# A change to a kernel

A Trainium2 kernel in Tile. Each change is traced through the code before it is run; then its result is given, and at the end why.

## The inputs

From the reference program:

~~~python
kernel_name = 'mk_adaln_ffn_d1_seqx_r2_4aee00'
~~~

The reference program's inputs, by name, type and shape:

~~~text
x: float32 [4, 1024, 1024]
fside_BxSxS_0: float32 [4, 1024, 1024]
cond_512: float32 [4, 256]
L0_cond_w: float32 [1024]
L0_cond_u: float32 [1024]
L0_ffn_w_r: float32 [1024]
L0_ffn_b_r: float32 []
L0_ffn_w1: float32 [1024, 4096]
L0_ffn_b1: float32 [4096]
L0_ffn_w2: float32 [4096, 1024]
L0_ffn_b2: float32 [1024]
~~~

## The kernel

This version passes the check below. Parts that the changes do not touch are left out, as marked.

~~~python
from contextlib import ExitStack
from itertools import chain
import numpy as np
import concourse.bass as bass
import concourse.tile as tile
from concourse import bass_isa, mybir
from concourse.masks import make_identity
from concourse._compat import with_exitstack
F32 = mybir.dt.float32
F16 = mybir.dt.float16
BF16 = mybir.dt.bfloat16
I32 = mybir.dt.int32
AF = mybir.ActivationFunctionType
ALU = mybir.AluOpType
AX = mybir.AxisListType
PSUM = bass.MemoryType.PSUM
DRAM = bass.MemoryType.DRAM
B, T, C, F, TD = 4, 1024, 1024, 4096, 256
K = T // 2
P = 128
NT = T // P
NC = C // P
NF = F // P
NS = K // P
G = 2
FG = NF // G
FAST, FAST1 = 2, 3
SEVEN = (1, 2, 6, 7, 5, 4, 3)
NP = FG // 2
E30 = float(np.exp(np.float32(30.0)))
@with_exitstack
def adaln_ffn(ctx, tc, x, f, cond, cw, cu, w_r, b_r, w1, b1, w2, b2, out):
    nc = tc.nc
    V, A, PE, PL, SP = nc.vector, nc.scalar, nc.tensor, nc.gpsimd, nc.sync
    const = ctx.enter_context(tc.tile_pool(name="const", bufs=1))
    sm = ctx.enter_context(tc.tile_pool(name="sm", bufs=2))
    dram = ctx.enter_context(tc.tile_pool(name="dram", bufs=1, space=DRAM))
    wpool = ctx.enter_context(tc.tile_pool(name="wpool", bufs=4))
    early = ExitStack()
    rawp = early.enter_context(tc.tile_pool(name="rawp", bufs=3, side="right"))
    first = ExitStack()
    pp1 = first.enter_context(tc.tile_pool(name="pp1", bufs=1))
    pp2 = first.enter_context(tc.tile_pool(name="pp2", bufs=2))
    pq = first.enter_context(tc.tile_pool(name="pq", bufs=1, space=PSUM))
    x_rows = x.rearrange("b t c -> (b t) c")
    out_rows = out.rearrange("b t c -> (b t) c")
    yscr = [dram.tile([T, C], F32, name=f"yscr{b}") for b in range(B)]
    w1s = [dram.tile([P, 4096], F16, name=f"w1s{i}") for i in range(16)]
    w2s = [dram.tile([P, 4096], F16, name=f"w2s{i}") for i in range(16)]
    w1t = [dram.tile([P, 4096], F16, name=f"w1t{i}") for i in range(16)]
    w2t = [dram.tile([P, 4096], F16, name=f"w2t{i}") for i in range(16)]
    ident = const.tile([P, P], F32, name="ident")
    make_identity(nc, ident)
    ones = const.tile([P, P], F32, name="ones")
    PL.memset(ones, 1.0)
    iota = const.tile([P, K], F16, name="iota")
    PL.iota(iota, pattern=[[1, K]], base=0, channel_multiplier=0, allow_small_or_imprecise_dtypes=True)
    tok = const.tile([P, NT], F16, name="tok")
    PL.iota(tok, pattern=[[P, NT]], base=0, channel_multiplier=1, allow_small_or_imprecise_dtypes=True)
    after = const.tile([P, T], mybir.dt.int8, name="after")
# ... lines 61 to 64 left out
    behind = const.tile([P, NT], F32, name="behind")
    PL.iota(behind, pattern=[[-P, NT]], base=T - 1, channel_multiplier=-1, allow_small_or_imprecise_dtypes=True)
    one = const.tile([P, 1], F16, name="one")
    PL.memset(one, 1.0)
    ngd = const.tile([P, 2], F32, name="ngd")
    PL.memset(ngd[:, 0:1], -1e-8)
    PL.memset(ngd[:, 1:2], 1e-8)
    junk_a = const.tile([P, T], BF16, name="junk_a")
    junk_v = const.tile([P, K], BF16, name="junk_v")
    cols = const.tile([P, NF + 2 * NC], F32, name="cols")
# ... lines 75 to 77 left out
    small = pp1.tile([NF + 2 * NC, P], F32, name="small")
    cnd = pp1.tile([P, B * TD // P], F32, name="cnd")
    own = const.tile([P, B], F32, name="own")
    wr_b = const.tile([P, C], F32, name="wr_b")
    b2_b = const.tile([P, C], F32, name="b2_b")
    br_b = const.tile([P, 1], F32, name="br_b")
    def small_inputs():
        A.dma_start(out=small[0:NF, :], in_=b1.rearrange("(a p) -> a p", p=P))
        A.dma_start(out=small[NF : NF + NC, :], in_=cw.rearrange("(a p) -> a p", p=P))
        A.dma_start(out=small[NF + NC : NF + 2 * NC, :], in_=cu.rearrange("(a p) -> a p", p=P))
        A.dma_start(out=cnd, in_=cond.rearrange("b (q t) -> (b q) t", t=B * TD // P))
        PL.affine_select(own, ones[:, 0:B], pattern=[[-P // B, B]], compare_op=ALU.is_ge, fill=0.0, base=0, channel_multiplier=1)
        PL.affine_select(own, own, pattern=[[P // B, B]], compare_op=ALU.is_gt, fill=0.0, base=P // B, channel_multiplier=-1)
    def wide_inputs():
        SP.dma_start(out=wr_b, in_=w_r.rearrange("(o c) -> o c", o=1).to_broadcast([P, C]))
        SP.dma_start(out=br_b, in_=b_r.rearrange("(o c) -> o c", o=1).to_broadcast([P, 1]))
    def step(gen):
        return next(gen, "end") if gen is not None else "end"
    def pow2_scale(dst, src, name, room=0):
        t = sm.tile([P, 1], I32, name=f"pw_t{name}", tag="pw_t")
        e = sm.tile([P, 2], I32, name=f"pw_e{name}", tag="pw_e")
        V.tensor_scalar(t, src.bitcast(I32), 23, None, ALU.logical_shift_right)
        V.tensor_scalar(t, t, 1, None, ALU.add)
        V.tensor_scalar(t, t, 1, None, ALU.logical_shift_right)
        V.tensor_scalar(e[:, 0:1], t, -1, 205 - room, ALU.mult, ALU.add)
        V.tensor_scalar(e[:, 1:2], t, 49 + room, None, ALU.add)
        V.tensor_scalar(dst.bitcast(I32), e, 23, None, ALU.logical_shift_left)
    def sum_all(dst, src):
        r = sm.tile([P, 1], F32, name="sa_r")
        V.tensor_reduce(r, src, AX.X, ALU.add)
        ps = pm.tile([P, 1], F32, name="sa_ps", tag="pm")
        PE.matmul(ps, ones, r, start=True, stop=True)
        V.tensor_copy(dst, ps)
    dec = const.tile([P, B, NC], F32, name="dec")
    gain = const.tile([P, B, NC], F32, name="gain")
    start = const.tile([P, B, NC], F32, name="start")
    ngc = const.tile([P, B], F32, name="ngc")
    b1n = const.tile([P, 1], F32, name="b1n")
    sums = []
    def first_sums():
        r = sm.tile([P, 2], F32, name="sa_r2", bufs=1)
        for i, (_, src) in enumerate(sums):
            V.tensor_reduce(r[:, i : i + 1], src, AX.X, ALU.add)
        yield
        ps = pq.tile([P, 2], F32, name="sa_ps2", tag="kps0")
        PE.matmul(ps, ones, r, start=True, stop=True)
        for i, (dst, _) in enumerate(sums):
            V.tensor_copy(dst, ps[:, i : i + 1])
    def decays():
        psm = pq.tile([P, NF + 2 * NC], F32, name="psm", tag="num")
        PE.transpose(psm, small, ident[0 : NF + 2 * NC, 0 : NF + 2 * NC])
        V.tensor_copy(cols, psm)
        part = const.tile([P, 1], F32, name="part")
        V.tensor_reduce(part, cnd, AX.X, ALU.add)
        V.tensor_scalar(own, own, part, None, ALU.mult)
        dw = const.tile([P, NC], F32, name="dw")
        A.activation(dw, wc, AF.Exp)
        A.activation(dw, dw, AF.Exp, scale=-1.0)
        yield
        csum = pq.tile([P, B], F32, name="csum", tag="den", bufs=2)
        PE.matmul(csum, ones, own, start=True, stop=True)
        tf = const.tile([P, B], F32, name="tf")
        A.activation(tf, csum, AF.Tanh, scale=0.5)
        dsc = const.tile([P, B], F32, name="dsc")
        V.tensor_scalar(dsc, tf, 0.25, 0.75, ALU.mult, ALU.add)
        for b in range(B):
            V.tensor_scalar(dec[:, b, :], dw, dsc[:, b : b + 1], None, ALU.mult)
            if b == 0:
                yield
        V.tensor_scalar(tf, tf, 0.5, 0.5, ALU.mult, ALU.add)
        V.tensor_scalar(ngc, tf, -0.1, -0.4, ALU.mult, ALU.add)
        b1s = sm.tile([P, 1], F32, name="b1s", bufs=1)
        A.activation(junk_a[:, 0:NF], b1c, AF.Square, accum_out=b1s)
        yield
        sums.append((b1n, b1s))
    def gains():
        d, c = dec.rearrange("p b n -> p (b n)"), gain.rearrange("p b n -> p (b n)")
        dn = sm.tile([P, B * NC], F32, name="dn", bufs=1)
        V.tensor_scalar(dn, d, 1.0, -1.0, ALU.subtract, ALU.mult)
        V.scalar_tensor_tensor(c, d, 1.0, dn, ALU.add, ALU.mult)
        V.tensor_scalar(c, c, 2.0**-40, None, ALU.max)
        V.reciprocal(dn, c)
        V.tensor_tensor(start.rearrange("p b n -> p (b n)"), d, dn, ALU.mult)
    w1r = w1.rearrange("(kc p) (i c) -> i p kc c", p=P, c=2 * P)
    w2r = w2.rearrange("(i a p) (h c) -> h i p a c", p=P, a=4, h=2)
    frob = [[const.tile([P, 1], F32, name=f"frob{k}{g}") for g in range(G)] for k in range(2)]
    wsc = [[const.tile([P, 2], F32, name=f"wsc{k}{g}") for g in range(G)] for k in range(2)]
    NCH = 16 // G
    def wload(k, i, name, q=SP, pool=None):
        raw = (pool or rawp).tile([P, 2048], F32, name=f"{name}{k}_{i}", tag="big" if pool else "raw")
        if k == 0:
            q.dma_start(out=raw.rearrange("p (a c) -> p a c", a=8), in_=w1r[i])
        else:
            q.dma_start(out=raw.rearrange("p (a c) -> p a c", a=4), in_=w2r[i % 2, i // 2])
        return raw
    def weight_stats(k, g):
        st = const.tile([P, NCH], F32, name=f"st{k}{g}")
        raws = [wload(k, g * NCH, "raws")]
        for i in range(NCH):
            yield
            if i + 1 < NCH:
                raws.append(wload(k, g * NCH + i + 1, "raws"))
            A.activation(raws[i], raws[i], AF.Square, accum_out=st[:, i : i + 1])
        yield
        if k + g == 0:
            sums.append((frob[k][g], st))
        else:
            sum_all(frob[k][g], st)
        yield
        pow2_scale(wsc[k][g], frob[k][g], f"w{k}{g}", room=1)
    def pin(ins):
        tc.keep_in_program_order(ins)
    state = [dict() for _ in range(B)]
    def cond_tile(b, ct):
        st = state[b]
        if ct == 0:
            st["scp"] = sm.tile([P, NT, NC // 2], F32, name="scp")
            st["sqp"] = sm.tile([P, NC], F32, name="sqp")
        even = ct % 2 == 0
        cs2 = slice(ct // 2 * 2 * P, (ct // 2 + 1) * 2 * P)
        cs = slice(ct * P, (ct + 1) * P)
        db_ = dec[:, b, ct : ct + 1].to_broadcast([P, T])
        v = {}
        def pair(t):
            return t.rearrange("p n a c -> p n (a c)")
        def load():
            v["fk"] = cp2.tile([P, NT, P], F32, name="fk", tag="fk")
            SP.dma_start(out=v["fk"], in_=f[b].rearrange("(n p) c -> p n c", p=P)[:, :, cs])
            if even:
                st["xs"] = cp2.tile([P, NT, 2, P], F32, name="xs")
                SP.dma_start(out=pair(st["xs"]), in_=x[b].rearrange("(n p) c -> p n c", p=P)[:, :, cs2])
            v["xs"] = st["xs"]
            v["y"] = v["xs"][:, :, ct % 2, :]
        def s0():
            v["kps"] = kps = pc.tile([P, T], F32, name="kps", tag="pc")
            for n in range(NT):
                PE.transpose(kps[:, n * P : (n + 1) * P], v["fk"][:, n, :], ident)
        def exps():
            v["ek"] = cp1.tile([P, T], F32, name="ek")
            v["eu"] = cp1.tile([P, T], F32, name="eu")
            pin(A.activation(v["ek"], v["kps"], AF.Exp))
            pin(A.activation(v["eu"], v["kps"], AF.Exp, bias=uc[:, ct : ct + 1]))
        def s1():
            V.tensor_scalar(v["ek"], v["ek"], E30, gain[:, b, ct : ct + 1], ALU.min, ALU.mult)
            v["ekv"] = cp1.tile([P, T], F32, name="ekv")
            V.tensor_tensor(v["ekv"], v["ek"], v["kps"], ALU.mult)
            v["euv"] = cp1.tile([P, T], F32, name="euv")
            V.scalar_tensor_tensor(v["euv"], v["eu"], E30, v["kps"], ALU.min, ALU.mult)
            if even:
                SP.dma_start(out=out[b].rearrange("(n p) c -> p n c", p=P)[:, :, cs2], in_=pair(v["xs"]))
        def fore(to, src):
            v[to] = z = cp1.tile([P, T], F32, name=to)
            V.tensor_tensor_scan(z, db_, v[src], 0.0, ALU.mult, ALU.add)
            v["z" + to] = z0 = sm.tile([P, 1], F32, name="z0", bufs=4)
            V.tensor_scalar(z0, z[:, T - 1 : T], start[:, b, ct : ct + 1], None, ALU.mult)
        def back(to):
            z = v[to]
            V.tensor_tensor_scan(z[:, ::-1], db_, z[:, ::-1], v["z" + to], ALU.mult, ALU.add)
        def s2():
            fore("df", "ek")
            fore("nf", "ekv")
        def s3():
            back("nf")
        def s4():
            back("df")
            df = v["df"]
            V.scalar_tensor_tensor(df, v["eu"], E30, df, ALU.min, ALU.add)
        def relu():
            v["r0"] = r0 = cp1.tile([P, T], F32, name="r0")
            pin(A.activation(r0, v["df"], AF.Relu, bias=ngd[:, 0:1]))
        def ln():
            pin(A.activation(v["r0"], v["r0"], AF.Ln, bias=ngd[:, 1:2]))
        def recip():
            r0 = v["r0"]
            pin(A.activation(r0, r0, AF.Exp, scale=-1.0))
        def s4b():
            V.tensor_tensor(v["nf"], v["nf"], v["euv"], ALU.add)
        def s5():
            df, nf, r0 = v["df"], v["nf"], v["r0"]
            V.scalar_tensor_tensor(df, df, 1e-8, r0, ALU.max, ALU.mult)
            V.scalar_tensor_tensor(nf, nf, ngc[:, b : b + 1], r0, ALU.mult, ALU.mult)
            V.scalar_tensor_tensor(nf, df, 2.0, nf, ALU.subtract, ALU.mult)
        def s6():
            v["qps"] = qps = pc.tile([P, NT, P], F32, name="qps", tag="pc")
            for n in range(NT):
                PE.transpose(qps[:, n, :], v["nf"][:, n * P : (n + 1) * P], ident)
            A.activation(v["y"], v["y"], AF.Tanh, scale=0.5)
        def s7():
            y = v["y"]
            V.scalar_tensor_tensor(y, y, 1.0, v["qps"], ALU.add, ALU.mult)
            if not even:
                y2 = pair(v["xs"])
                for n in range(NT):
                    V.scalar_tensor_tensor(
                        junk_v[:, n % 2 * 2 * P : (n % 2 + 1) * 2 * P], y2[:, n, :], 1.0, wr_b[:, cs2], ALU.mult, ALU.mult,
                        accum_out=st["scp"][:, n, ct // 2 : ct // 2 + 1],
                    )
            A.activation(junk_a[:, 0:T].rearrange("p (n c) -> p n c", c=P), y, AF.Square, accum_out=st["sqp"][:, ct : ct + 1])
        def s8():
            if not even:
                SP.dma_start(out=yscr[b].rearrange("(n p) c -> p n c", p=P)[:, :, cs2], in_=pair(v["xs"]))
        v.update(load=load, s0=s0, exps=exps, s1=s1, s2=s2, s3=s3, s4=s4, relu=relu, ln=ln, recip=recip, s4b=s4b, s5=s5, s6=s6, s7=s7, s8=s8)
        return v
    def cond_steps(b):
        tiles = [cond_tile(b, ct) for ct in range(NC)]
# ... lines 283 to 298 left out
        for i in range(NC + 1):
            t = tiles[i] if i < NC else None
            p = tiles[i - 1] if i else None
            if t:
                if i + 1 < NC:
                    tiles[i + 1]["load"]()
                t["s1"]()
                yield
            if p:
                p["s5"]()
            yield
            if p:
                p["s6"]()
            if t:
                t["s2"]()
                yield
                t["s4"]()
                yield
                t["s3"]()
            if p:
                p["s7"]()
            yield
            if p:
                p["s8"]()
            if t:
                t["s4b"]()
                exps(t, tiles[i + 1] if i + 1 < NC else None)
                yield
    def first_tile(ct):
        b = 0
        st = state[0]
        cs = slice(ct * P, (ct + 1) * P)
        d = dec[:, 0, ct : ct + 1]
        db_ = d.to_broadcast([P, T])
        v = {}
        def scores(count):
            for _ in range(min(count, len(st["todo"]))):
                y, w, acc = st["todo"].pop(0)
                at = len(st["todo"]) % 2 * 2 * P
                V.scalar_tensor_tensor(junk_v[:, at : at + y.shape[-1]], y, 1.0, w, ALU.mult, ALU.mult, accum_out=acc)
        def load():
            v["fk"] = pp2.tile([P, NT, P], F32, name="fk0")
            (A if ct == 1 else SP).dma_start(out=v["fk"], in_=f[b].rearrange("(n p) c -> p n c", p=P)[:, :, cs])
        def loadx():
            v["xs"] = pp2.tile([P, NT, P], F32, name="xs0", bufs=3)
            (A if ct < 2 else SP).dma_start(out=v["xs"], in_=x[b].rearrange("(n p) c -> p n c", p=P)[:, :, cs])
        def s0():
            v["kps"] = kps = pq.tile([P, T], F32, name="kps0")
            for n in range(NT):
                PE.transpose(kps[:, n * P : (n + 1) * P], v["fk"][:, n, :], ident)
            v["ek"] = pp2.tile([P, T], F32, name="ek0")
            A.activation(v["ek"], kps, AF.Exp)
            if ct == 0:
                V.tensor_scalar(v["ek"], v["ek"], E30, None, ALU.min)
        def s0b():
            v["eu"] = pp2.tile([P, T], F32, name="eu0")
            A.activation(v["eu"], v["kps"], AF.Exp, bias=uc[:, ct : ct + 1])
            if ct % 2 == 0:
                st["y"] = pp2.tile([P, NT, 2, P], F32, name="y0", bufs=3)
            v["pair"] = st["y"].rearrange("p n a c -> p n (a c)")
            v["y"] = st["y"][:, :, ct % 2, :]
            A.activation(v["y"], v["xs"], AF.Tanh, scale=0.5)
            if ct > 1:
                PL.tensor_scalar(v["ek"], v["ek"], E30, None, ALU.min)
                PL.tensor_scalar(v["eu"], v["eu"], E30, None, ALU.min)
        def scan2(fw, bw, src):
            v[fw] = pp2.tile([P, T], F32, name=fw + "0")
            V.tensor_tensor_scan(v[fw], db_, v[src], 0.0, ALU.mult, ALU.add)
            v[bw] = pp2.tile([P, T + 1], F32, name=bw + "0")
            V.memset(v[bw][:, T : T + 1], 0.0)
            V.tensor_tensor_scan(v[bw][:, 0:T][:, ::-1], db_, v[src][:, ::-1], 0.0, ALU.mult, ALU.add)
        def sums(name, fw, bw, last):
            v[name] = ps = pq.tile([P, NT, P], F32, name=name, bufs=2 if name == "den" else 1)
            for n in range(NT):
                sl = slice(n * P, (n + 1) * P)
                PE.matmul(ps[:, n, :], v[fw][:, sl], ident, start=True, stop=False)
                PE.matmul(ps[:, n, :], v[bw][:, n * P + 1 : (n + 1) * P + 1], v["dg"], start=False, stop=False)
                PE.matmul(ps[:, n, :], v[last][:, sl], ident, start=False, stop=True)
        def s1():
            v["ekv"] = pp1.tile([P, T], F32, name="ekv0")
            if ct == 1:
                V.tensor_scalar(v["ek"], v["ek"], E30, None, ALU.min)
            V.tensor_tensor(v["ekv"], v["ek"], v["kps"], ALU.mult)
            if ct < 2:
                V.tensor_scalar(v["eu"], v["eu"], E30, None, ALU.min)
            v["euv"] = pp2.tile([P, T], F32, name="euv0")
            V.tensor_tensor(v["euv"], v["eu"], v["kps"], ALU.mult)
            SP.dma_start(out=out[b].rearrange("(n p) c -> p n c", p=P)[:, :, cs], in_=v["xs"])
        def s2():
            v["dg"] = dg = pp2.tile([P, P], F32, name="dg0")
            V.tensor_scalar(dg, ident, d, None, ALU.mult)
            scan2("df", "bb", "ek")
            scan2("nf", "nb", "ekv")
            sums("den", "df", "bb", "eu")
        def s2b():
            sums("num", "nf", "nb", "euv")
        def s3():
            v["r0"] = r0 = pp1.tile([P, NT, P], F32, name="r00")
            A.preload_act_table_set("natural_log_exp_and_others")
            A.activation(r0, v["den"], AF.Relu, bias=ngd[:, 0:1])
            A.activation(r0, r0, AF.Ln, bias=ngd[:, 1:2])
            A.activation(r0, r0, AF.Exp, scale=-1.0)
        def s4():
            r0 = v["r0"]
            v["e"] = e = pp1.tile([P, NT, P], F32, name="e0")
            V.scalar_tensor_tensor(e, v["den"], 1e-8, r0, ALU.max, ALU.mult)
            scores(2)
        def s4b():
            r0, y, e = v["r0"], v["y"], v["e"]
            V.scalar_tensor_tensor(r0, v["num"], ngc[:, b : b + 1], r0, ALU.mult, ALU.mult)
            scores(1)
            V.scalar_tensor_tensor(e, e, 2.0, r0, ALU.subtract, ALU.mult)
            scores(1)
            V.scalar_tensor_tensor(y, y, 1.0, e, ALU.add, ALU.mult)
            SP.dma_start(out=yscr[b].rearrange("(n p) c -> p n c", p=P)[:, :, cs], in_=y)
        def s5():
            y, ws = v["y"], cs
            col = ct // 2 if ct < NC - 2 else ct - NC // 2 + 1
            if ct % 2 and ct < NC - 2:
                y, ws = v["pair"], slice((ct - 1) * P, (ct + 1) * P)
            if ct % 2 or ct >= NC - 2:
                for n in range(NT):
                    st["todo"].append((y[:, n, :], wr_b[:, ws], st["scp"][:, n, col : col + 1]))
            A.activation(junk_a[:, 0:T].rearrange("p (n c) -> p n c", c=P), v["y"], AF.Square, accum_out=st["sqp"][:, ct : ct + 1])
        v.update(load=load, loadx=loadx, s0=s0, s0b=s0b, s1=s1, s2=s2, s2b=s2b, s3=s3, s4=s4, s4b=s4b, s5=s5, scores=scores)
        return v
    def first_cond(extra, later):
        st = state[0]
        st["scp"] = sm.tile([P, NT, NC // 2 + 1], F32, name="scp0", bufs=1)
        st["sqp"] = sm.tile([P, NC], F32, name="sqp")
        st["todo"] = []
        tiles = [first_tile(ct) for ct in range(NC)]
        A.preload_act_table_set("exp_and_others")
        tiles[0]["load"]()
        small_inputs()
        tiles[0]["loadx"]()
        tiles[1]["load"]()
        tiles[1]["loadx"]()
        step(later)
        tiles[0]["s0"]()
        step(later)
        tiles[0]["s0b"]()
        wide_inputs()
        for i in range(NC):
            if i + 2 < NC:
                tiles[i + 2]["load"]()
                tiles[i + 2]["loadx"]()
            tiles[i]["s1"]()
            if i:
                tiles[i - 1]["s3"]()
            else:
                step(extra)
            if i + 1 < NC:
                tiles[i + 1]["s0"]()
                tiles[i + 1]["s0b"]()
            if i:
                tiles[i - 1]["s2b"]()
            if i < NC - 1:
                step(extra)
            tiles[i]["s2"]()
            if i == 0:
                step(later)
            if i > 1:
                tiles[i - 2]["s5"]()
            if i:
                tiles[i - 1]["s4"]()
                tiles[i - 1]["s4b"]()
        step(extra)
        tiles[-1]["s3"]()
        tiles[-1]["s2b"]()
        tiles[-2]["s5"]()
        tiles[-2]["scores"](8)
        step(extra)
        step(later)
        both = first_sums()
        step(both)
        tiles[-1]["s4"]()
        step(both)
        tiles[-1]["s4b"]()
        tiles[-1]["s5"]()
        tiles[-1]["scores"](12)
        SP.dma_start(out=b2_b, in_=b2.rearrange("(o c) -> o c", o=1).to_broadcast([P, C]))
    def topk_steps(b):
        st = state[b]
        sc = sm.tile([P, NT], F32, name="sc")
        V.tensor_reduce(sc, st["scp"], AX.X, ALU.add)
        V.tensor_scalar(sc, sc, br_b, None, ALU.add)
        m = sm.tile([P, 1], F32, name="m")
        V.tensor_reduce(m, st["sqp"], AX.X, ALU.add)
        st["ma"] = ma = sm.tile([P, 1], F32, name="ma")
        PL.partition_all_reduce(ma, m, P, bass_isa.ReduceOp.max)
        sps = pc.tile([P, T], F32, name="sps", tag="pc")
        for n in range(NT):
            PE.transpose(sps[:, n * P : (n + 1) * P], sc[:, n : n + 1].to_broadcast([P, P]), ident)
        st["ysc"] = ysc = sm.tile([P, 2], F32, name="ysc")
        pow2_scale(ysc, ma, f"y{b}", room=2 if b >= FAST1 else 0)
        if b >= FAST1:
            bts = xp.tile([P, 4, T], F16, name="bts", tag="big")
            ysels = xp.tile([P, 2, C], F32, name="ysels", tag="big")
        yield
        rk = pm.tile([P, NT], F32, name="rk", tag="pm")
        won = sm.tile([P, NT], F32, name="won")
        for n in range(NT):
            lo = n * P
            bt = cp2.tile([P, T], F16, name="bt", bufs=3) if b < FAST1 else bts[:, n % 4, :]
            V.scalar_tensor_tensor(
                bt[:, lo:T], sps[:, lo:T], sc[:, n : n + 1], after[:, 0 : T - lo], ALU.is_le, ALU.mult,
                accum_out=won[:, n : n + 1],
            )
            for i in range(n, NT):
# ... lines 509 to 512 left out
            if n % 4 == 3:
                yield
        V.tensor_tensor(won, behind, won, ALU.subtract)
        rank = sm.tile([P, NT], F32, name="rank")
        V.tensor_tensor(rank, rk, won, ALU.add)
        ips = pm.tile([P, NS], F32, name="ips", tag="pm")
        for n in range(NT):
            if n % 2 == 0:
                hots = cp2.tile([P, T], F16, name="hots", tag="bt", bufs=3) if b < FAST1 else bts[:, n // 2, :]
# ... lines 522 to 528 left out
        st["idx"] = idx = sm.tile([P, NS], I32, name="idx")
        V.tensor_copy(idx, ips)
        st["idg"] = idg = sm.tile([P, NS], I32, name="idg", bufs=3)
        V.tensor_scalar(idg, ips, float(b * T), None, ALU.add)
        ysel = [None] * NS
        def gather(s):
            if b == 0:
                ysel[s] = ffn.tile([P, C], F32, name=f"ysel{s}", tag=f"xb{s}")
            else:
                ysel[s] = cp2.tile([P, C], F32, name=f"ysel{s}", tag="fk") if b < FAST1 else ysels[:, s % 2, :]
            PL.indirect_dma_start(
                out=ysel[s], out_offset=None, in_=yscr[b],
                in_offset=bass.IndirectOffsetOnAxis(ap=idx[:, s : s + 1], axis=0),
                bounds_check=T - 1, oob_is_err=False,
            )
        ahead = NS if b == 0 else 2
        for s in range(ahead):
            gather(s)
        yield
        yield
        st["xT"] = xT = ffn.tile([P, NC, 2, K], F16, name="xT")
        if b >= FAST1:
            x32 = [xp.tile([P, 4, K], F32, name=f"x32{h}", tag="big") for h in range(2)]
            st["xS"] = xS = xp.tile([P, NC, 2, K], F16, name="xS", bufs=1)
        for s in range(NS):
            for h in range(2):
                ps = pm.tile([P, 4, P], F32, name="xps", tag="pm")
# ... lines 556 to 559 left out
                lo = xT[:, h * 4 : h * 4 + 4, 1, s * P : (s + 1) * P]
                A.activation(hi, ps, AF.Copy, scale=st["ysc"][:, 0:1])
                V.scalar_tensor_tensor(lo, ps, st["ysc"][:, 0:1], hi, ALU.mult, ALU.subtract)
                if b >= FAST1:
                    A.activation(x32[h][:, :, s * P : (s + 1) * P], ps, AF.Copy)
            if s + ahead < NS:
                gather(s + ahead)
            yield
        if b >= FAST1:
            for h in range(2):
                a11, a21, a12, a22 = x32[h].rearrange("p (m a) (t c) -> a t p m c", a=2, t=2).rearrange("a t p m c -> (a t) p m c")
                left_sums(a22, a11, a21, a12, a11, a12, a21, a22)
                for q in range(2):
                    src = x32[h][:, 2 * q : 2 * q + 2, :]
                    hi, lo = [xS[:, 4 * h + 2 * q : 4 * h + 2 * q + 2, i, :] for i in range(2)]
                    A.activation(hi, src, AF.Copy, scale=st["ysc"][:, 0:1])
                    V.scalar_tensor_tensor(lo, src, st["ysc"][:, 0:1], hi, ALU.mult, ALU.subtract)
                    yield
    def base_load(b):
        st = state[b]
        st["xb"] = []
        for s in range(NS):
            t = ffn.tile([P, C], F32, name=f"xb{s}")
            PL.indirect_dma_start(
                out=t, out_offset=None, in_=x_rows,
                in_offset=bass.IndirectOffsetOnAxis(ap=st["idg"][:, s : s + 1], axis=0),
                bounds_check=B * T - 1, oob_is_err=False,
            )
            st["xb"].append(t)
    def base_bias(b, s):
        t = state[b]["xb"][s]
        pin(V.tensor_tensor(t, t, b2_b, ALU.add))
    def h_scale(b, g):
        st = state[b]
        hb = sm.tile([P, 1], F32, name="hb")
        V.tensor_scalar(hb, st["ma"], frob[0][g], b1n, ALU.mult, ALU.add)
        V.tensor_scalar(hb, hb, 2.0, None, ALU.mult)
        hsc = sm.tile([P, 2], F32, name="hsc", bufs=3)
        pow2_scale(hsc, hb, f"h{b}{g}", room=2 if b >= FAST else 0)
        iv1 = sm.tile([P, 1], F32, name="iv1", bufs=3)
        V.tensor_tensor(iv1, st["ysc"][:, 1:2], wsc[0][g][:, 1:2], ALU.mult)
        st["hsc"], st["iv1"] = hsc, iv1
    order = []
    for b in range(B):
        for g in range(G):
            if b < FAST1:
                order += [(0, g * NCH + i) for i in range(NCH)]
            else:
                order += [(3, (g * NCH + i, t)) for i in range(0, NCH, 2) for t in range(4)]
            if b < FAST:
                order += [(1, (g * NCH // 2 + i) * 2 + h) for h in range(2) for i in range(NCH // 2)]
            else:
                order += [(2, (g, p, q)) for p in SEVEN for q in range(2)]
    NO = 2 * 16
    wt_of = {}
    def fetch(n, q=SP):
        if n >= len(order) or n in wt_of:
            return
        k, i = order[n]
        if n < NO:
            wt_of[n] = [wload(k, i, "raw", q), None]
            return
        wt = wpool.tile([P, 2, 2048], F16, name=f"w{n}", tag="w")
        if k < 2:
            SP.dma_start(out=wt.rearrange("p a c -> p (a c)"), in_=(w1s, w2s)[k][i])
        elif k == 3:
            i, t = i
            src, q = ((w1s, (0, 2)), (w1t, (1, 3)), (w1t, (0, 2)), (w1s, (3,)))[t]
            for x in range(2):
                part = src[i + x].rearrange("p (q r) -> p q r", q=4)[:, q[0] : q[-1] + 1 : 2]
                dst = wt.rearrange("p a (x r) -> p a x r", x=2)[:, 0 : len(q), x]
                SP.dma_start(out=dst, in_=part)
        else:
            g, p, q = i
            src, h, a = {1: (w2s, 0, 0), 2: (w2s, 0, 1), 3: (w2s, 1, 1), 4: (w2t, 0, 1), 5: (w2t, 0, 0), 6: (w2t, 1, 1), 7: (w2t, 1, 0)}[p]
            dst = wt.rearrange("p i (r c) -> i p r c", c=512)
            for j in range(2):
                part = src[(g * NCH // 2 + q * 2 + j) * 2 + h].rearrange("p (r a c) -> a p r c", a=2, c=512)
                SP.dma_start(out=dst[j], in_=part[a])
        wt_of[n] = [None, wt]
    converted = set()
    def split(k, wt, raw, scale, part):
        if k == 0:
            qs = slice(2 * part, 2 * part + 2)
# ... lines 644 to 653 left out
    def convert(n, part):
        if n >= NO or (n, part) in converted:
            return
        converted.add((n, part))
        k, i = order[n]
        if part == 0:
            wt_of[n][1] = wpool.tile([P, 2, 2048], F16, name=f"w{k}_{i}", tag="w")
        raw, wt = wt_of[n]
        split(k, wt, raw, wsc[k][i // NCH][:, 0:1], part)
    def right_sums(b11, b12, b21, b22):
        for out, x, y in ((b11, b12, b11), (b12, b22, b12), (b22, b22, b11), (b21, b21, b22)):
            V.tensor_tensor(out, x, y, ALU.subtract)
            yield
    def left_sums(s1, s2, s3, s4, a11, a12, a21, a22):
        for out, x, y, op in (
            (s1, a21, a22, ALU.add), (s3, a11, a21, ALU.subtract), (s2, s1, a11, ALU.subtract), (s4, a12, s2, ALU.subtract),
        ):
            V.tensor_tensor(out, x, y, op)
    def combine1_steps(tiles, stage=None):
        for i in tiles:
            raw = wload(0, i, "rawt", pool=stage)
            yield
            q = raw.rearrange("p (m q c) -> q p m c", m=4, q=4)
            yield from right_sums(*q)
            wt = stage.tile([P, 2, 2048], F16, name=f"vt{i}", tag="big") if stage else wpool.tile([P, 2, 2048], F16, name=f"vt{i}", tag="w")
            for part in range(2):
                split(0, wt, raw, wsc[0][i // NCH][:, 0:1], part)
                yield
            SP.dma_start(out=w1t[i], in_=wt.rearrange("p a c -> p (a c)"))
    def combine_steps():
        for i in range(NCH):
            raws = [wload(1, 2 * i + h, "rawt") for h in range(2)]
            yield
            (b11, b21), (b12, b22) = [r.rearrange("p (m a c) -> a p m c", m=2, a=2) for r in raws]
            yield from right_sums(b11, b12, b21, b22)
            for h in range(2):
                wt = wpool.tile([P, 2, 2048], F16, name=f"wt{i}{h}", tag="w")
                for part in range(2):
                    split(1, wt, raws[h], wsc[1][2 * i // NCH][:, 0:1], part)
                    yield
                SP.dma_start(out=w2t[2 * i + h], in_=wt.rearrange("p a c -> p (a c)"))
    def store(n):
        if 0 <= n < NO:
            k, i = order[n]
            SP.dma_start(out=(w1s, w2s)[k][i], in_=wt_of[n][1].rearrange("p a c -> p (a c)"))
    def l1_slot(b, g, n, j, fl):
        st = state[b]
# ... lines 701 to 703 left out
        ps = pm.tile([P, K], F32, name="l1", tag="pm")
# ... lines 705 to 713 left out
        if b < FAST:
            ht = ffn.tile([P, 2, K], F16, name=f"h{fl}")
            st["hs"].append(ht)
            h32 = h32p.tile([P, K], F32, name="h32")
        else:
            if not odd:
                st["h2"] = h32p.tile([P, 2, K], F32, name="h2", tag="h32")
            h2 = st["h2"]
            h32 = h2[:, odd, :]
        def act():
            A.activation(h32, ps, AF.Gelu_apprx_tanh, bias=b1c[:, fc : fc + 1], scale=iv1)
            if b < FAST:
                A.activation(ht[:, 0, :], h32, AF.Copy, scale=hsc[:, 0:1])
        def dve():
            V.scalar_tensor_tensor(ht[:, 1, :], h32, hsc[:, 0:1], ht[:, 0, :], ALU.mult, ALU.subtract)
        if b < FAST:
            return [("a", act), ("v", dve)]
        return [("a", act)] + ([("v", lambda: left_operands(b, k, h2, hsc))] if odd else [])
    def left_operands(b, k, h2, hsc):
        a11, a12, a21, a22 = h2[:, 0, 0:256], h2[:, 1, 0:256], h2[:, 0, 256:512], h2[:, 1, 256:512]
        sums = h32p.tile([P, 4, 256], F32, name="hsum", bufs=1)
        t0 = ffn.tile([P, 2, 2, 256], F16, name="t0", tag=f"h{k}")
        t1 = ffn.tile([P, 2, 2, 256], F16, name="t1", tag=f"h{NP + k}")
        t2 = hx.tile([P, 2, 2, 256], F16, name=f"t2{k}")
        t3 = hx.tile([P, 2, 1, 256], F16, name=f"t3{k}")
        for t, src in ((t0, h2[:, :, 0:256]), (t3, h2[:, 1:2, 256:512]), (t1, sums[:, 0:2, :]), (t2, sums[:, 2:4, :])):
            if t is t1:
                left_sums(*[sums[:, i, :] for i in range(4)], a11, a12, a21, a22)
            A.activation(t[:, 0], src, AF.Copy, scale=hsc[:, 0:1])
            V.scalar_tensor_tensor(t[:, 1], src, hsc[:, 0:1], t[:, 0], ALU.mult, ALU.subtract)
        state[b]["ops"].append({1: (t0, 0), 2: (t0, 1), 3: (t2, 1), 4: (t3, 0), 5: (t1, 0), 6: (t1, 1), 7: (t2, 0)})
    def couple_steps(b, g, i, n):
        st = state[b]
        xT, xS, hsc, iv1 = st["xT"], st["xS"], st["hsc"], st["iv1"]
        h2 = xp.tile([P, 2, 2, K], F32, name="h2c", tag="big")
        lo, hi = slice(0, 256), slice(256, 512)
        left = {1: (xT, 0, lo), 2: (xT, 1, lo), 4: (xT, 1, hi), 5: (xS, 1, hi), 6: (xS, 0, lo), 7: (xS, 0, hi), 3: (xS, 1, lo)}
        right = {1: (0, 0), 2: (0, 1), 6: (1, 1), 7: (1, 0), 5: (2, 0), 4: (2, 1), 3: (3, 0)}
        banks = {}
        def gelu(x, e, cs, src=None):
            fc = 2 * (i + x) + e
            dst = h2[:, x, e, cs]
            A.activation(dst, dst if src is None else src, AF.Gelu_apprx_tanh, bias=b1c[:, fc : fc + 1], scale=iv1)
        def after(p, x, acc):
            h = h2[:, x]
            if p in (1, 6, 7):
                A.activation(h[:, int(p == 7), lo if p == 1 else hi], acc, AF.Copy)
            elif p in (2, 5, 4):
                dst = h[:, int(p == 5), lo if p == 2 else hi]
                V.tensor_tensor(dst, acc, dst, ALU.add)
                if p == 5:
                    gelu(x, 1, hi)
                if p == 4:
                    gelu(x, 0, slice(0, 512))
            else:
                gelu(x, 1, lo, acc)
                left_operands(b, i % NCH + x, h, hsc)
        for p in SEVEN:
            src, par, cs = left[p]
            t, slot = right[p]
            bank = {1: 0, 6: 0, 5: 0, 3: 0, 2: 1, 7: 2, 4: 2}[p]
            wt = wt_of[n + t][1].rearrange("p a (x r) -> p (a x) r", x=2)
            again = p not in (1, 2, 7)
            for x in range(2):
                if not again:
                    banks[bank, x] = pm.tile([P, 512], F32, name=f"l1_{bank}", tag="pm")
                acc = banks[bank, x][:, 0:256]
                w = wt[:, 2 * slot + x].rearrange("p (l m c) -> l m p c", l=2, m=4)
                for m in range(4):
                    xm = src[:, 2 * m + par]
                    PE.matmul(acc, w[0, m], xm[:, 0, cs], start=not again and m == 0, stop=False, skip_group_check=again)
                    PE.matmul(acc, w[0, m], xm[:, 1, cs], start=False, stop=False, skip_group_check=again)
                    PE.matmul(acc, w[1, m], xm[:, 0, cs], start=False, stop=m == 3, skip_group_check=again)
                yield [("v", lambda p=p, x=x, acc=acc: after(p, x, acc))]
    def seven_steps(b, n):
        st = state[b]
        iv2 = st["iv2"]
        banks = {}
        lo, hi = slice(0, 512), slice(512, 1024)
        xb = st["xb"]
        def mm(p, q, tb, pairs):
            wt = wt_of[n[p, q]][1].rearrange("p i (l m c) -> p l i m c", l=2, m=2)
            chain_ = {1: 0, 6: 0, 5: 0, 3: 0, 2: 1, 7: 2, 4: 2}[p]
            if p in (1, 2, 7) and (chain_, tb) not in banks:
                banks[chain_, tb] = pm.tile([P, 512], F32, name=f"acc{chain_}", tag="pm")
            acc = banks[chain_, tb]
            for m in pairs:
                t, o = st["ops"][q * 4 + m][p]
                ss = slice(tb * P, (tb + 1) * P)
                first = p in (1, 2, 7) and q + m == 0
                last = q * 4 + m == NP - 1
# ... lines 805 to 808 left out
                PE.matmul(acc, t[:, 1, o, ss], hi, start=False, stop=last, skip_group_check=again)
            return acc
        def read(acc, dsts):
            def go():
                for s, cs in dsts:
                    V.scalar_tensor_tensor(xb[s][:, cs], acc, iv2, xb[s][:, cs], ALU.mult, ALU.add)
            return go
        to = {1: (0, lo), 2: (0, lo), 6: (2, lo), 7: (2, hi), 5: (2, hi), 4: (2, lo), 3: (0, hi)}
        for p in SEVEN:
            for q in range(2):
                for tb in range(2):
                    acc = mm(p, q, tb, range(4))
                    s, cs = to[p]
                    yield [("f", read(acc, [(s + tb, cs)]))] if q else []
    def l2_slot(b, g, n, i, half, j):
        st = state[b]
        hs = st["hs"]
        wt = wt_of[n][1].rearrange("p l (a c) -> p l a c", a=4)
        last_i = i == NCH // 2 - 1
        for s in (2 * j, 2 * j + 1):
            if i == 0:
                st["acc"][s] = pm.tile([P, 512], F32, name="acc", tag="pm")
            acc = st["acc"][s]
            ss = slice(s * P, (s + 1) * P)
            for a in range(4):
                ht = hs[4 * i + a]
# ... lines 835 to 837 left out
        if not last_i:
            return None
        iv2, hsl = st["iv2"], slice(half * 512, (half + 1) * 512)
        pairs = [(st["xb"][s], st["acc"][s]) for s in (2 * j, 2 * j + 1)]
        def fin():
            for xb, acc in pairs:
                V.scalar_tensor_tensor(xb[:, hsl], acc, iv2, xb[:, hsl], ALU.mult, ALU.add)
        return fin
    def scatter(b, s):
        st = state[b]
        ins = PL.indirect_dma_start(
            out=out_rows, out_offset=bass.IndirectOffsetOnAxis(ap=st["idg"][:, s : s + 1], axis=0),
            in_=st["xb"][s], in_offset=None, bounds_check=B * T - 1, oob_is_err=False,
        )
        for other in st["scat"]:
            tc.declare_no_dep(ins.ins, other.ins, reason="the ranks are a permutation: no two slots hold the same token")
        st["scat"].append(ins)
    stats = weight_stats(0, 0)
    with tc.manual_schedule():
        later = decays()
        first_cond(stats, later)
        first.close()
        pc = ctx.enter_context(tc.tile_pool(name="pc", bufs=1, space=PSUM))
        pm = ctx.enter_context(tc.tile_pool(name="pm", bufs=6, space=PSUM))
        ffn = ctx.enter_context(tc.tile_pool(name="ffn", bufs=1))
        h32p = ctx.enter_context(tc.tile_pool(name="h32p", bufs=2))
        conds = ExitStack()
        cp1 = conds.enter_context(tc.tile_pool(name="cp1", bufs=1))
        cp2 = conds.enter_context(tc.tile_pool(name="cp2", bufs=2))
        stats2 = weight_stats(1, 0)
        step(stats2)
        fetch(0)
        fetch(1)
        for n, _ in enumerate(topk_steps(0)):
            if n == 0:
                step(stats)
            if n == 3:
                h_scale(0, 0)
                for p in range(3):
                    convert(p // 2, p % 2)
                fetch(2, PL)
        stats = stats2
    tc.no_sync_barrier()
    gains()
    later = []
    n = -1
    prep = None
    xp = None
    def last_cond_done():
        nonlocal xp, prep
        conds.close()
        xp = ctx.enter_context(tc.tile_pool(name="xp", bufs=5, reuse_waits="tile"))
        return
        yield
    for b in range(B):
        st = state[b]
        st["acc"] = [None] * NS
        st["scat"] = []
        if b == FAST:
            early.close()
            hx = ctx.enter_context(tc.tile_pool(name="hx", bufs=1, side="right", reuse_waits="tile"))
        base_load(b)
        nxt = None
        if b + 1 < B:
            nxt = chain(cond_steps(b + 1), last_cond_done() if b + 2 == B else (), topk_steps(b + 1))
        if b == FAST - 1:
            prep = chain(combine_steps(), combine1_steps(range(NCH)))
        s = 0
        s0 = 20 if b >= FAST1 else 3
        pace = {"l1": (8, 8, 5, 99)[b], "l2": 99, "l7": 3, "lc": 99}
        for g in range(G):
            st["hs"], st["ops"] = [], []
            seven = None
            if b < FAST1:
                work = [("l1", i, j, 0) for i in range(NCH) for j in range(2)]
            else:
                work = [("lc", i, j, 0) for i in range(0, NCH, 2) for j in range(14)]
            first2 = len(work)
            if b < FAST:
                work += [("l2", i, j, h) for h in range(2) for i in range(NCH // 2) for j in range(2)]
            else:
                work += [("l7", p, q, tb) for p in range(7) for q in range(2) for tb in range(2)]
            for w, (kind, i, j, half) in enumerate(work):
# ... lines 921 to 926 left out
                if w == first2:
                    st["iv2"] = sm.tile([P, 1], F32, name="iv2")
                    V.tensor_tensor(st["iv2"], st["hsc"][:, 1:2], wsc[1][g][:, 1:2], ALU.mult)
                acts, dves = [q for q in later if q[0] == "a"], [q for q in later if q[0] == "v"]
                fins = [q for q in later if q[0] == "f"]
                later = []
                for q in acts + fins:
                    q[1]()
# ... lines 935 to 938 left out
                if kind == "l1":
                    later += l1_slot(b, g, n, j, 2 * i + j)
                elif kind == "lc":
                    if j == 0:
                        couple = couple_steps(b, g, g * NCH + i, n)
                    later += next(couple)
                elif kind == "l2":
                    fin = l2_slot(b, g, n, i, half, j)
                    if fin:
                        later.append(("f", fin))
                else:
                    if w == first2:
                        seven = seven_steps(b, {(p, q): n + 2 * k + q for k, p in enumerate(SEVEN) for q in range(2)})
                    later += next(seven)
                if b == 0:
                    convert(n + 1, j)
                    if j == 1:
                        store(n)
                    if s in (15, 31):
                        stats = weight_stats(*((0, 1) if s == 15 else (1, 1)))
                        step(stats)
                    elif s % 3 != 2 or s in (29, 44):
                        step(stats)
                if nxt is not None and w % pace[kind] != 2:
                    step(nxt)
                for q in dves:
                    q[1]()
                for _ in range((2 if s < 48 else 1) if b < FAST1 or kind == "l7" else 0):
                    step(prep)
                if s0 <= s < s0 + NS:
                    base_bias(b, s - s0)
                if g == 0 and w == len(work) - 2:
                    h_scale(b, 1)
                    if b >= FAST1:
                        while step(prep) != "end":
                            pass
                if g == 1 and w == len(work) - 1 and b + 1 < B:
                    while step(nxt) != "end":
                        pass
                    while step(prep) != "end":
                        pass
                    if b + 2 == B:
                        prep = combine1_steps(range(NCH, 2 * NCH), xp)
                    h_scale(b + 1, 0)
                s += 1
        for q in later:
            q[1]()
        later = []
        for q in range(NS):
            scatter(b, (q + 2) % NS if b >= FAST else q)
_INS = [
# ... lines 990 to 992 left out
_OUTS = [((4, 1024, 1024), 'float32')]
def kernel(**inputs):
# ... lines 995 to 1001 left out
    for name in _INS:
# ... lines 1003 to 1006 left out
        args.append(nc.dram_tensor(f"in_{name}_dram", a.shape, _mybir.dt.from_np(a.dtype), kind="ExternalInput").ap())
    for i, (shape, dtype) in enumerate(_OUTS):
        dt = _mybir.dt.from_np(_np.dtype(dtype))
        args.append(nc.dram_tensor(f"out_{i}_dram", shape, dt, kind="ExternalOutput").ap())
    with _tile.TileContext(nc) as tc:
        adaln_ffn(tc, *args)
    r = _run(nc, [arrays], core_ids=[0])
    got = tuple(r.results[0][f"out_{i}_dram"] for i in range(len(_OUTS)))
    return got[0]
~~~

## The check

Each version is built for the chip and then run in the instruction-level simulator with its race detector on. The run must end, and the outputs must be finite and agree with the reference within bounds. A version can fail by a data race, a semaphore race, a deadlock, NaN or inf, wrong values, a read of memory that it has not written, or a refusal by the build. The simulator fills memory that was never written with NaN and refuses most reads of bytes that still belong to an earlier tile. Tile gives a tile its slot at its first write; tiles of one tag take their slots in the order in which the code first writes them, while other ready work may be reordered; a deadlock over slots is found when the kernel is built.

## Change 1, to the kernel above

~~~diff
--- before.py
+++ after.py
@@ -331,6 +331,11 @@
         d = dec[:, 0, ct : ct + 1]
         db_ = d.to_broadcast([P, T])
         v = {}
+        cs2 = slice(ct // 2 * 2 * P, (ct // 2 + 1) * 2 * P)
+        def rows(a):
+            return a[b].rearrange("(n p) c -> p n c", p=P)
+        def wide(t):
+            return t.rearrange("p n a c -> p n (a c)")
         def scores(count):
             for _ in range(min(count, len(st["todo"]))):
                 y, w, acc = st["todo"].pop(0)
@@ -340,8 +345,13 @@
             v["fk"] = pp2.tile([P, NT, P], F32, name="fk0")
             (A if ct == 1 else SP).dma_start(out=v["fk"], in_=f[b].rearrange("(n p) c -> p n c", p=P)[:, :, cs])
         def loadx():
-            v["xs"] = pp2.tile([P, NT, P], F32, name="xs0", bufs=3)
-            (A if ct < 2 else SP).dma_start(out=v["xs"], in_=x[b].rearrange("(n p) c -> p n c", p=P)[:, :, cs])
+            if ct % 2 == 0:
+                st["xs"] = pp2.tile([P, NT, 2, P], F32, name="xs0")
+            v["xs"] = st["xs"]
+            if ct < 2:
+                A.dma_start(out=v["xs"][:, :, ct, :], in_=rows(x)[:, :, cs])
+            elif ct % 2 == 0:
+                SP.dma_start(out=wide(v["xs"]), in_=rows(x)[:, :, cs2])
         def s0():
             v["kps"] = kps = pq.tile([P, T], F32, name="kps0")
             for n in range(NT):
@@ -355,9 +365,12 @@
             A.activation(v["eu"], v["kps"], AF.Exp, bias=uc[:, ct : ct + 1])
             if ct % 2 == 0:
                 st["y"] = pp2.tile([P, NT, 2, P], F32, name="y0", bufs=3)
-            v["pair"] = st["y"].rearrange("p n a c -> p n (a c)")
+            v["pair"] = wide(st["y"])
             v["y"] = st["y"][:, :, ct % 2, :]
-            A.activation(v["y"], v["xs"], AF.Tanh, scale=0.5)
+            if ct < 2:
+                A.activation(v["y"], v["xs"][:, :, ct, :], AF.Tanh, scale=0.5)
+            elif ct % 2 == 0:
+                A.activation(v["pair"], wide(v["xs"]), AF.Tanh, scale=0.5)
             if ct > 1:
                 PL.tensor_scalar(v["ek"], v["ek"], E30, None, ALU.min)
                 PL.tensor_scalar(v["eu"], v["eu"], E30, None, ALU.min)
@@ -383,7 +396,8 @@
                 V.tensor_scalar(v["eu"], v["eu"], E30, None, ALU.min)
             v["euv"] = pp2.tile([P, T], F32, name="euv0")
             V.tensor_tensor(v["euv"], v["eu"], v["kps"], ALU.mult)
-            SP.dma_start(out=out[b].rearrange("(n p) c -> p n c", p=P)[:, :, cs], in_=v["xs"])
+            if ct % 2:
+                SP.dma_start(out=rows(out)[:, :, cs2], in_=wide(v["xs"]))
         def s2():
             v["dg"] = dg = pp2.tile([P, P], F32, name="dg0")
             V.tensor_scalar(dg, ident, d, None, ALU.mult)
@@ -410,7 +424,10 @@
             V.scalar_tensor_tensor(e, e, 2.0, r0, ALU.subtract, ALU.mult)
             scores(1)
             V.scalar_tensor_tensor(y, y, 1.0, e, ALU.add, ALU.mult)
-            SP.dma_start(out=yscr[b].rearrange("(n p) c -> p n c", p=P)[:, :, cs], in_=y)
+            if ct >= NC - 2:
+                SP.dma_start(out=rows(yscr)[:, :, cs], in_=y)
+            elif ct % 2:
+                SP.dma_start(out=rows(yscr)[:, :, cs2], in_=v["pair"])
         def s5():
             y, ws = v["y"], cs
             col = ct // 2 if ct < NC - 2 else ct - NC // 2 + 1
@@ -422,7 +439,7 @@
             A.activation(junk_a[:, 0:T].rearrange("p (n c) -> p n c", c=P), v["y"], AF.Square, accum_out=st["sqp"][:, ct : ct + 1])
         v.update(load=load, loadx=loadx, s0=s0, s0b=s0b, s1=s1, s2=s2, s2b=s2b, s3=s3, s4=s4, s4b=s4b, s5=s5, scores=scores)
         return v
-    def first_cond(extra, later):
+    def first_cond(extra, more, later):
         st = state[0]
         st["scp"] = sm.tile([P, NT, NC // 2 + 1], F32, name="scp0", bufs=1)
         st["sqp"] = sm.tile([P, NC], F32, name="sqp")
@@ -455,6 +472,7 @@
                 tiles[i - 1]["s2b"]()
             if i < NC - 1:
                 step(extra)
+                step(more)
             tiles[i]["s2"]()
             if i == 0:
                 step(later)
@@ -469,6 +487,7 @@
         tiles[-2]["s5"]()
         tiles[-2]["scores"](8)
         step(extra)
+        step(more)
         step(later)
         both = first_sums()
         step(both)
@@ -855,7 +874,8 @@
     stats = weight_stats(0, 0)
     with tc.manual_schedule():
         later = decays()
-        first_cond(stats, later)
+        more = weight_stats(0, 1)
+        first_cond(stats, more, later)
         first.close()
         pc = ctx.enter_context(tc.tile_pool(name="pc", bufs=1, space=PSUM))
         pm = ctx.enter_context(tc.tile_pool(name="pm", bufs=6, space=PSUM))
@@ -876,7 +896,7 @@
                 for p in range(3):
                     convert(p // 2, p % 2)
                 fetch(2, PL)
-        stats = stats2
+        stats = chain(more, stats2)
     tc.no_sync_barrier()
     gains()
     later = []
@@ -954,10 +974,10 @@
                     convert(n + 1, j)
                     if j == 1:
                         store(n)
-                    if s in (15, 31):
-                        stats = weight_stats(*((0, 1) if s == 15 else (1, 1)))
+                    if s == 15:
+                        stats = weight_stats(1, 1)
                         step(stats)
-                    elif s % 3 != 2 or s in (29, 44):
+                    elif s < 15 or s % 5 in (0, 2):
                         step(stats)
                 if nxt is not None and w % pace[kind] != 2:
                     step(nxt)
~~~

### Trace

1. The hunks, in order.
   - `first_tile` gains `cs2`, `rows` and `wide`.
   - `loadx`: `xs0` becomes a pair tile [P, 8, 2, 128] F32 (8 KiB), with `pp2`'s default 2 slots in place of 3 of 4 KiB. Tiles 0 and 1 load by halves on the ACT queue, later pairs whole on SP.
   - `s0b`: Tanh per half for ct < 2, per pair for even ct ≥ 2.
   - `s1`: `out` is stored per pair at odd ct.
   - `s4b`: `yscr` is stored per pair at odd ct < 6, by halves for ct 6 and 7.
   - `first_cond` gains `more`, stepped inside the i loop and once after it. `more` is `weight_stats(0, 1)`, whose tiles use tag `raw` of `rawp` (bufs=3).
   - `stats = chain(more, stats2)`.
   - The main loop's stepping schedule changes.

2. Names and shapes. `rows(yscr)` takes `yscr[0]`, a [T, C] tile, and rearranges it as the removed line did. `b` is 0 in `first_tile`. `cs2` is 0:256 for ct 0 and 1, and 768:1024 for ct 6 and 7. `wide` gives [P, 8, 256], matching the DRAM slice. SBUF grows by 16 - 12 = 4 KiB. In KiB, the printed tiles of this phase are about 105 in `pp2`, 13 in `pp1`, 32 in `wpool`, 24 in `rawp` and 15 in `const`, plus small `sm` tiles, so roughly 190 of 208. No refusal arises there.

3. Does an odd tile find its pair? `loadx` is called in the order 0, 1, 2, …, so `st["xs"]` set at even ct is what `v["xs"]` takes at the next ct. Slot reuse: pair (4,5) loads at i=2, after pair (0,1)'s out store in `tiles[1]["s1"]` at i=1. Pair (6,7) loads at i=4, after the store of (2,3) at i=3. All readers are traced before the overwrite, so Tile orders it.

4. Is `y0` overwritten early by the wide Tanh? Its slot for ct=6 is taken at i=5. Pair (0,1)'s eight scores are queued by `tiles[1]["s5"]` at i=3 and drained four at i=3 and four at i=4. Its store is traced at i=2. For ct=3, the wide Tanh at ct=2 filled half 1 before `tiles[3]["s4b"]` reads it. The `yscr` store at odd ct follows both halves' final `scalar_tensor_tensor`. Columns 0–767 are stored by pairs and 768–1023 by halves, so every byte is written once.

5. Step count of `weight_stats`, with NCH = 8. Step 1 loads chunk 0. Step k, for 2 to 8, loads chunk k-1 and squares chunk k-2. Step 9 squares chunk 7, step 10 sums, step 11 scales. `extra` gets two steps at i=0, one at each of i=1..6, and two after the loop, ten in all; the eleventh comes in the top-k loop at n=0. `wsc[0][0]` therefore exists before `convert` at n=3.

6. Slots of `raw` while the two generators interleave. Call their chunks r and m. The write order is r0, r1, m0, r2, m1, r3, m2, r4, … When m1 loads, r1 has been squared; when r3 loads, m0 has been squared; when m2 loads, r2 has been squared. At i=6, r7 loads with r6's square and m6 loads with m5's. Inside the loop three slots suffice.

7. What does `more` leave behind? It gets seven steps for i=0..6 and one after the loop, eight in all. Step 8 writes m7 and squares m6. The line `A.activation(raws[i], raws[i], AF.Square, …)` for m7 belongs to step 9, which is not in `first_cond`. The old code had no such leftover: `extra`'s ninth step squared r7.

8. The lines following in the same `manual_schedule` block are `step(stats2)`, `fetch(0)` and `fetch(1)`. `step(stats2)` writes one `raw` tile, s0, squared only in a later step. `fetch(0)` and `fetch(1)` write f0 and f1 with tag `raw`. Before the change the live tiles were s0, f0 and f1: exactly three. Now m7, s0, f0 and f1 want three slots. At f1's first write no slot has had its last reader traced: m7 and s0 wait for main-loop steps, f0 for `convert` at n=3.

9. Could f0's conversion free f1's slot out of order? `convert(0, 0)` and `convert(0, 1)` do not need f1, so an engine running ahead could release f0. `split` is partly left out, so its engines cannot be named. Granting that, `convert(1, 0)` reads only half of f1, and `fetch(2, PL)` writes f2 in the same block. Live then: m7, s0, f1, f2, four again. In the old code `fetch(2, PL)` came after f0's conversion and fitted exactly as s0, f1, f2.

10. When is m7 released? In the top-k loop `step(stats)` still steps the original `stats` generator, since `stats = chain(more, stats2)` runs afterwards. Step 9 of `more` therefore occurs at s=0 of the main loop, beyond `tc.no_sync_barrier()`. Under the manual order, f1's write, or at latest f2's, needs a slot whose release stands after the barrier, while the work past it stands behind that write. If the Square may be hoisted over the barrier, the cycle dissolves; no printed line allows it.

11. Main-loop counts. s=0 and s=1 run steps 9 and 10 of `more`; s=2 runs its scale and goes on into `stats2`, which ends at s=11, before the w2 conversions. `weight_stats(1, 1)` starts at s=15 and takes its ten remaining steps at s=17, 20, 22, 25, 27, 30, 32, 35, 37 and 40. `wsc[0][1]` exists before `h_scale(0, 1)` at s=30. Values and order hold here.

12. The data paths of the pair tiles close. The one open fault is slot demand: four live `raw` tiles against `bufs=3`, with m7's last reader traced after the manual block. It would appear at build time, before any numeric effect. The forecast is a deadlock over `rawp`'s slots; the remaining doubt is how far the scheduler lets other engines run past the blocked write.

Verdict before the run: it deadlocks (chance of passing: 24 in 100).

### Result

The version deadlocked.

~~~text
DeadlockException: Deadlock detected!
Tile raw0_2_1309 (needed by I-1310, InstDMACopy from kernel.py::169) is waiting for a slot of tag 'raw' of pool 'rawp' (bufs=3); all of that tag's slots are held by raw0_1_1127, raws0_15_1071, raws1_0_1123.
If the tiles on a line above must be live at the same time, raise bufs= for their tag or give some of them another tag.
  line 1031, in kernel: with _tile.TileContext(nc) as tc:
~~~

## Trying a fix

Steps 7 to 10 found this fault. The waiting raw0_2_1309 is f2 from `fetch(2, PL)`; the holders raw0_1_1127, raws0_15_1071 and raws1_0_1123 are f1, m7 and s0, against bufs=3. Step 9 of `more`, the square that releases m7, has to precede s0.

~~~diff
--- before.py
+++ after.py
@@ -885,4 +885,5 @@
         cp1 = conds.enter_context(tc.tile_pool(name="cp1", bufs=1))
         cp2 = conds.enter_context(tc.tile_pool(name="cp2", bufs=2))
+        step(more)
         stats2 = weight_stats(1, 0)
         step(stats2)
~~~

With m7 squared before `stats2` starts, s0, f0 and f1 fill the three slots, and f2 takes f0's after its conversion, as before the change. No space is added. The remaining steps of `more` fall at s=0 and s=1, and `stats2` ends at s=10, before the w2 conversions. What remains is a possible later fault in the changed main-loop schedule or in the pair tiles, which the deadlock hid. Chance of passing: 80 in 100.

The patched version passed the check.

The pass confirms that squaring m7 before `stats2` starts cures the deadlock; the patched version was not run on a chip. It gives up only deferring that Square to the main loop, and no other printed place needs it. One phrase overstates: "has to precede s0". With the other lines as they are, the count needs m7 released no later than the write of f2 by `fetch(2, PL)`, so the patch orders slightly earlier than the minimum; the step of `stats2` that squares s0 first loads another `raw` tile. No hunk was tested alone.

## Why change 1 failed

A tile counts against `bufs` from its first write until its last access, read or write, and in a manually scheduled block followed by `tc.no_sync_barrier()` a write cannot count on a reader written after the barrier. The limit comes from the message and the count from the code; that the barrier keeps those readers back is inferred from the result. Before the change one unsquared chunk crossed the block's end, which left exactly room for the two fetched tiles.

On a chip. The build stops while the instructions are being ordered, so no program exists and nothing reaches a chip.

The trace in hindsight. The forecast was right. Steps 7 to 10 decided it, and they hold. Step 9 could not see all of `split` and granted that f0's slot might be freed; the message, which lists no raw0_0, fits that. Step 10's "stands after the barrier" assumed that the Square is not hoisted; the result fits that too. Its "or at latest f2's" was the place that failed. The patched version passed with one more step of `more` inside the block.

To carry over. When a change interleaves a prefetching generator into a manually scheduled block, list the tiles it has loaded but not yet read at the block's end, and add every later first write of the same tag in that block against `bufs`. Count a tile as held until its last access, such as the second half of a conversion.
